# A change to a kernel

A Trainium2 kernel in raw Bass. Each change is traced through the code before it is run; then its result is given, and at the end why.

## The inputs

The reference program's inputs, by name, type and shape:

~~~text
x: float32 [16, 112, 256]
ctx_1024: float32 [16, 375, 256]
mask_Bx1xSxS2_ff1: float32 [16, 1, 112, 375]
g_xattn: float32 [2]
g_ffn: float32 [2]
L0_xattn_Wq: float32 [256, 1024]
L0_xattn_Wk: float32 [256, 1024]
L0_xattn_Wv: float32 [256, 1024]
L0_xattn_Wo: float32 [1024, 256]
L0_xattn_bo: float32 [256]
L0_ffn_w_gate: float32 [768, 256]
L0_ffn_w_up: float32 [768, 256]
L0_ffn_w_down: float32 [256, 768]
L1_xattn_wq_w: float32 [256, 256]
L1_xattn_wq_b: float32 [256]
L1_xattn_wk_w: float32 [256, 256]
L1_xattn_wk_b: float32 [256]
L1_xattn_wv_w: float32 [256, 256]
L1_xattn_wv_b: float32 [256]
L1_xattn_wo_w: float32 [256, 256]
L1_xattn_wo_b: float32 [256]
L1_ffn_norm_weight: float32 [256]
L1_ffn_router_w: float32 [8, 256]
L1_ffn_sw1: float32 [256, 1024]
L1_ffn_sb1: float32 [1024]
L1_ffn_sw2: float32 [1024, 256]
L1_ffn_sb2: float32 [256]
L1_ffn_ew1: float32 [8, 256, 1024]
L1_ffn_eb1: float32 [8, 1024]
L1_ffn_ew2: float32 [8, 1024, 256]
L1_ffn_eb2: float32 [8, 256]
~~~

## The kernel

This version passes the check below. Parts that the changes do not touch are left out, as marked.

~~~python
import concourse.bass as bass
from concourse import mybir
from contextlib import ExitStack
F32 = mybir.dt.float32
F16 = mybir.dt.float16
U32 = mybir.dt.uint32
I32 = mybir.dt.int32
ALU = mybir.AluOpType
ACT = mybir.ActivationFunctionType
AX = mybir.AxisListType
B, S, D, NC = 16, 112, 256, 375
T = B * S
# ... lines 13 to 21 left out
HC1 = FF1 // 128
E = 8
MAXT = (2 * T + E * 127) // 128
PACK = 7
NPACK = (MAXT + PACK - 1) // PACK
# ... lines 27 to 29 left out
XR = 3
QBLK = 32
TG = 4
NG = B // TG
GW = TG * S
NP = H // 2
WS = 32.0
# ... lines 37 to 39 left out
def wait(eng, sem, n):
    if not (isinstance(n, int) and n <= 0):
        eng.wait_ge(sem, n)
class Chain:
    def __init__(self, eng, sem):
        self.eng, self.sem, self.n = eng, sem, 0
# ... lines 46 to 49 left out
def make_allocators(nc, ctx):
    def sb(name, shape, dt=F32):
        return ctx.enter_context(nc.sbuf_tensor(name, shape, dt))
    def ps(name, shape, dt=F32):
        return ctx.enter_context(nc.psum_tensor(name, shape, dt))
    def sem(name):
        return ctx.enter_context(nc.semaphore(name))
# ... lines 57 to 63 left out
def setup_phase(nc, A, x_res, ident32, ident16, gates, x_in, g_in):
    with ExitStack() as ctx:
        sb, ps, sem = make_allocators(nc, ctx)
# ... lines 67 to 81 left out
def norm_phase(nc, tag, x_res, ident32, xh, xl, n_out=None, rms_w=None, quant=None, weights=((), 0), start=None,
               quantiser=None):
    with ExitStack() as ctx:
        sb, ps, sem = make_allocators(nc, ctx)
# ... lines 86 to 99 left out
        scaled, w_hi, w_lo, rms_in, tanh_done = (sem(f"{tag}_{n}") for n in (
# ... lines 101 to 189 left out
        def _(act):
            def split(i):
# ... lines 192 to 196 left out
                nc.scalar.activation(hi, st, ACT.Copy).then_inc(w_hi, 1)
# ... lines 198 to 219 left out
        def _(pe):
            for j in range(NG * KD):
                g, k = j // KD, j % KD
                pe.wait_ge(xn_ready, TG * (g + 1))
# ... lines 224 to 240 left out
def attention0_phase(nc, A, x_res, xh, xl, ident32, tanh_g, ctx16, start):
    SC = float(DH0) ** -0.5 / (WS * WS)
    PW = 384
    with ExitStack() as ctx:
        sb, ps, sem = make_allocators(nc, ctx)
# ... lines 246 to 256 left out
        gate = sb("a0_gate", [S, 1])
# ... lines 258 to 267 left out
        on = sb("a0_on", [S, IN0])
# ... lines 269 to 276 left out
        (ctx_in, bo_in, zeroed, ctx_hi, ctx_lo, scored, max_ready, exp_done,
         p_transposed, pt_hi, pt_lo, pv_done, job_done, job_hi, job_lo,
         o_ready, chain, bo_scaled, bo_added, ctx_kept) = (sem(f"a0_{n}") for n in names)
# ... lines 280 to 302 left out
        def _(sp):
            sp.dma_start(ctx32[:], A["ctxT"][:, :, 0:NC].rearrange("k p n -> p k n")).then_inc(ctx_in, 16)
            sp.dma_start(bo[:], A["L0_xattn_bo"].partition_broadcast(S)).then_inc(bo_in, 16)
            for b in range(B):
                sp.wait_ge(ctx_lo, b + 1)
# ... lines 308 to 310 left out
                wait(sp, ctx_kept, 16 * b)
                sp.dma_start(ctx16[b], cx[:, b % 2, :, :, :].rearrange("p a k n -> p (a k n)")).then_inc(ctx_kept, 16)
            sp.wait_ge(ctx_kept, 16 * B)
        @block.tensor
        def _(pe):
# ... lines 316 to 343 left out
            def job(name, b):
                i = NUMBER[name, b]
                wait(pe, job_lo, i - 1)
# ... lines 347 to 355 left out
            def scores(g):
                b, p = divmod(g, NP)
                pe.wait_ge(job_lo, max(NUMBER[f"K{p}", b], NUMBER[f"Q{p // 4}", b]) + 1)
                wait(pe, exp_done, 2 * g)
# ... lines 360 to 367 left out
            def transposes(g):
                for i in range(2):
                    pe.wait_ge(exp_done, 2 * g + i + 1)
                    wait(pe, pt_lo, 2 * (g - 1) + i + 1)
# ... lines 372 to 375 left out
            def weighted_values(g):
                b, p = divmod(g, NP)
                for i in range(2):
                    h = 2 * p + i
                    pe.wait_ge(pt_lo, 2 * g + i + 1)
                    if h == 0:
                        pe.wait_ge(job_lo, NUMBER["V02", b] + 1)
                        wait(pe, o_ready, 2 * b - 1)
                    if h == 8:
                        pe.wait_ge(job_lo, NUMBER["V12", b] + 1)
                        wait(pe, o_ready, 2 * b)
# ... lines 387 to 407 left out
        def _(act):
# ... lines 409 to 425 left out
            def exponentials(g):
                for i in range(2):
                    act.wait_ge(max_ready, 2 * g + i + 1)
                    h = 2 * (g % NP) + i
                    nc.scalar.activation(p32[:, g % 2, i, 0:NC], ps_s[0:S, i, 0:NC], ACT.Exp,
                                         bias=nb[:, g % 2, i:i + 1], scale=SC,
                                         accum_out=rsum[:, h:h + 1]).then_inc(exp_done, 1)
            def transposed_high(g):
                for i in range(2):
                    act.wait_ge(p_transposed, 2 * g + i + 1)
                    wait(act, pv_done, 2 * (g - 2) + i + 1)
# ... lines 437 to 471 left out
        def _(dve):
# ... lines 473 to 499 left out
            def maxima(g):
                for i in range(2):
                    dve.wait_ge(scored, 2 * g + i + 1)
                    wait(dve, max_ready, 2 * (g - 1) + i + 1)
# ... lines 504 to 510 left out
            def normalise(g):
                b, half = g // NP, (g % NP) // 4
# ... lines 513 to 516 left out
                nc.vector.tensor_tensor(
                    on[:, 512 * half:512 * half + 512].rearrange("p (h d) -> p h d", h=8),
                    ps_o[0:S, half, :].rearrange("p (h d) -> p h d", h=8),
                    rinv[:, hh].unsqueeze(2).to_broadcast([S, 8, DH0]), ALU.mult).then_inc(o_ready, 1)
# ... lines 521 to 541 left out
def feed_forward0_phase(nc, A, x_res, xh, xl, ident32, tanh_g):
    with ExitStack() as ctx:
        sb, ps, sem = make_allocators(nc, ctx)
# ... lines 545 to 552 left out
        gate = sb("f0_gate", [S, 1])
# ... lines 554 to 562 left out
        (job_done, copied, reduced, mx_part, mx_all, chain, scal, g_rounded, g_int, sig_done, u_rounded, t_done,
         g2_rounded, w_done, o_rounded, o_split, down_done, x_done,
         sig_raw, g2_int, o_hi) = (sem(f"f0_{n}") for n in names)
# ... lines 566 to 569 left out
        def _(pe):
            def group(g):
                for j in range(NJ):
                    w, o = (wup, wgt)[j // OC0], j % OC0
                    wait(pe, copied, g * NJ + (j - 5))
# ... lines 575 to 581 left out
            for t in range(B):
# ... lines 583 to 590 left out
                mm.then_inc(down_done, 1)
# ... lines 592 to 600 left out
        def _(act):
# ... lines 602 to 624 left out
            for g in range(NG):
# ... lines 626 to 629 left out
                nc.scalar.activation(oh[:, g, :, :], G[:, :, cc], ACT.Identity, bias=m_neg[:]).then_inc(o_hi, 1)
# ... lines 631 to 650 left out
        def add_down(dve, g):
            for t in range(g * TG, (g + 1) * TG):
                dve.wait_ge(down_done, t + 1)
# ... lines 654 to 656 left out
        def _(dve):
# ... lines 658 to 666 left out
            dve.wait_ge(reduced, 2 * NG)
# ... lines 668 to 685 left out
            nc.vector.tensor_reduce(mx[:, 2:3], omx[:, 0, :], AX.X, ALU.max).then_inc(mx_part, 1)
# ... lines 687 to 698 left out
            nc.vector.tensor_reduce(mx[:, 3:4], omx[:, 1, :], AX.X, ALU.max).then_inc(mx_part, 1)
# ... lines 700 to 712 left out
class WeightQuantiser:
    NAMES = ("L0_ffn_w_up", "L0_ffn_w_gate", "L0_ffn_w_down")
    def __init__(self, nc, A, wup, wgt, wdn, ident32):
        self.nc, self.A, self.out, self.ident32 = nc, A, (wup, wgt, wdn), ident32
    def allocate(self, sb, ps, sem):
# ... lines 718 to 724 left out
        self.w_in = [sem(f"qw_w_in{m}") for m in range(3)]
        (self.chain, self.scales, self.divided, self.rounded, self.whole, self.ready, self.transposed, self.hi_done,
         self.lo_done) = (sem(f"qw_{n}") for n in ("chain", "scales", "divided", "rounded", "whole", "ready",
# ... lines 728 to 779 left out
    def transpose(self, pe):
        for n, (m, k, c0, srcs) in enumerate(self.groups):
            pe.wait_ge(self.ready, m + 1)
            wait(pe, self.lo_done, n - 3)
# ... lines 784 to 800 left out
def attention1_phase(nc, A, x_res, xh, xl, ident32, ident16, tanh_g, ctx16, out, kept):
    SC = float(DH1) ** -0.5 / (WS * WS)
# ... lines 803 to 807 left out
    with ExitStack() as ctx:
        sb, ps, sem = make_allocators(nc, ctx)
# ... lines 810 to 815 left out
        bias = sb("a1_bias", [128, 3, KD])
        bias_q = sb("a1_bias_q", [128, 2, KD])
        bo, bo_g = sb("a1_bo", [S, D]), sb("a1_bo_g", [S, D])
        gate = sb("a1_gate", [S, 1])
# ... lines 820 to 832 left out
        on = sb("a1_on", [S, D])
# ... lines 834 to 842 left out
        (small_in, zeroed, own_made, scored, masked, max_ready, exp_done, p_transposed, pt_hi, hi_taken, pt_lo,
         pv_done, job_done, q_masked, job_hi, job_lo, o_ready, chain, bias_ready, bo_scaled,
         bo_added) = (sem(f"a1_{n}") for n in names)
        ctx_in = [sem(f"a1_ctx_in{i}") for i in range(2)]
        mask_in = [sem(f"a1_mask_in{i}") for i in range(2)]
# ... lines 848 to 867 left out
        def _(sp):
            def load(b):
                if b >= 2:
                    sp.wait_ge(job_done, NUMBER["V1", b - 2] + 1)
                sp.dma_start(cx[:, b % 2, :, :, :].rearrange("p a k n -> p (a k n)"), ctx16[b]
                             ).then_inc(ctx_in[b % 2], 16)
                wait(sp, masked, NP * (b - 1))
                sp.dma_start(maskt[:, b % 2, :], A["mask"][b]).then_inc(mask_in[b % 2], 16)
            sp.dma_start(bias_in[:], A["L1_qkv_bT"]).then_inc(small_in, 16)
            load(0)
            sp.dma_start(bo[:], A["L1_xattn_wo_b"].partition_broadcast(S)).then_inc(small_in, 16)
            def keep(b):
                sp.wait_ge(job_lo, NUMBER["W", b] + 1)
                sp.dma_start(out[b], x_res[:, b, :]).then_inc(kept, 16)
# ... lines 882 to 888 left out
        def _(pe):
            def job(name, b):
                i, c = NUMBER[name, b], b % 2
                wait(pe, job_lo, i)
# ... lines 893 to 922 left out
            def scores(g):
                b, p = divmod(g, NP)
                c, half = b % 2, p // 4
                pe.wait_ge(job_lo, max(NUMBER[f"K{half}", b], NUMBER["Q", b]) + 1)
                wait(pe, masked, g)
                for n, (q, k) in enumerate(((qh, kh), (qh, kl), (ql, kh))):
                    for i in range(2):
                        r = 2 * (p % 4 // 2) + i
                        rows = slice(32 * r, 32 * r + 32)
# ... lines 932 to 935 left out
            def transposes(g):
                wait(pe, pt_lo, g - 1)
# ... lines 938 to 950 left out
            def weighted_values(g):
# ... lines 952 to 954 left out
                if p == 0:
                    pe.wait_ge(job_lo, NUMBER["V0", b] + 1)
                    wait(pe, o_ready, b)
# ... lines 958 to 979 left out
        def _(act):
            def high(name, b):
# ... lines 982 to 993 left out
                elif name == "Q":
                    for par in range(2):
                        for k in range(KD):
                            nc.scalar.activation(q32[:, par, k, :], ps_j[:, k * S:(k + 1) * S], ACT.Identity,
                                                 bias=bias_q[:, par, k:k + 1], scale=own[:, par:par + 1]
# ... lines 999 to 1001 left out
                else:
                    for k in range(KD):
                        last = nc.scalar.activation(oth[:, k, :], ps_j[:, k * S:(k + 1) * S], ACT.Identity,
                                                    bias=bias[:, 2, k:k + 1])
                    last.then_inc(job_hi, 1)
            def exponentials(g):
                for i in range(2):
                    act.wait_ge(max_ready, 2 * g + i + 1)
                    nc.scalar.activation(p32[:, g % 2, i, 0:NC], s2[:, g % 2, i, :], ACT.Exp,
                                         bias=nb[:, g % 2, i:i + 1], scale=-1.0).then_inc(exp_done, 1)
            def transposed(g):
                return ps_t[0:KV, 2 * (g % 2):2 * (g % 2) + 2, 0:NKV * S].rearrange("p i (t s) -> p i t s", t=NKV)
            def probabilities_high(g):
                act.wait_ge(p_transposed, g + 1)
                wait(act, pv_done, g - 1)
# ... lines 1017 to 1021 left out
            nc.scalar.mul(bias[:], bias_in[:], WS).then_inc(bias_ready, 1)
# ... lines 1023 to 1052 left out
        def _(dve):
# ... lines 1054 to 1085 left out
            def maxima(g):
# ... lines 1087 to 1090 left out
                wait(dve, max_ready, 2 * (g - 1))
                r = g % 2
                nc.vector.tensor_tensor(s1[:, r], ps_s[0:S, :, 0:NC],
                                        maskt[:, b % 2:b % 2 + 1, :].to_broadcast([S, 2, NC]), ALU.mult
                                        ).then_inc(masked, 1)
                dve.wait_ge(masked, g + 1)
                link(nc.vector.tensor_scalar(fill[:, r], s1[:, r], 0.0, FILL, ALU.is_equal, ALU.mult))
                wait(dve, exp_done, 2 * (g - 1))
# ... lines 1099 to 1104 left out
            def normalise(b):
# ... lines 1106 to 1108 left out
                nc.vector.tensor_tensor(on[:].rearrange("p (h d) -> p h d", h=H), o[:, :, 0:DH1],
                                        rinv[:].unsqueeze(2).to_broadcast([S, H, DH1]), ALU.mult).then_inc(o_ready, 1)
            dve.wait_ge(bias_ready, 1)
            dve.wait_ge(own_made, 6)
            for par in range(2):
                nc.vector.tensor_scalar(bias_q[:, par, :], bias[:, 0, :], own[:, par:par + 1], None, ALU.mult
                                        ).then_inc(bias_ready, 1)
            nc.vector.tensor_scalar(bo_g[:], bo[:], tanh_g[0:S, 1:2], None, ALU.mult).then_inc(bo_scaled, 1)
            link(nc.vector.tensor_scalar(gate[:], tanh_g[0:S, 1:2], 1.0 / (WS * WS), None, ALU.mult))
            dve.wait_ge(zeroed, CONSTS)
            for name, b in FIRST:
                low(name, b)
            for g in range(SLOTS):
                if g < G:
                    maxima(g)
                for name, b in slot_job(g):
                    low(name, b)
# ... lines 1126 to 1132 stand in the diff
    with ExitStack() as ctx:
        sb, ps, sem = make_allocators(nc, ctx)
        norm = x_all[0:S]
        where = norm[:].rearrange("p t d -> p (t d)").bitcast(F16)
        at_row = where[:, 0:2 * B * 128].rearrange("p (n r) -> p n r", r=128)
        at_tile = where[:, 2 * B * 128:2 * B * (128 + 3 * MAXT)].rearrange("p (n a m) -> p n a m", a=3, m=MAXT)
# ... lines 1139 to 1148 left out
        num_e, num_t = sb("m_num_e", [128, E]), sb("m_num_t", [128, MAXT])
# ... lines 1150 to 1153 left out
        part16 = sb("m_part16", [S, 2, 2, B], F16)
        pos_tile, pos_row = sb("m_pos_tile", [S, 2, B]), sb("m_pos_row", [S, 2, B], F16)
        token, lane = sb("m_token", [S, 2, B], F16), sb("m_lane", [S, 128], F16)
        found_token, unfilled = sb("m_found_token", [128, MAXT]), sb("m_unfilled", [128, MAXT])
        tile_hot = sb("m_tile_hot", [128, MAXT, E])
        wts, tmp = sb("m_wts", [S, B, E]), sb("m_tmp", [S, B, E])
        before, ones = sb("m_before", [S, 128], F16), sb("m_ones", [S, 128], F16)
        sums = sb("m_sums", [128, 2, B, E])
        count = sb("m_count", [128, B, E])
        tiles, ends, base = sb("m_tiles", [128, E]), sb("m_ends", [128, 2, E]), sb("m_base", [128, E])
        slot, pos = sb("m_slot", [S, B, E]), sb("m_pos", [S, 2, B])
# ... lines 1165 to 1196 stand in the diff
        block = ctx.enter_context(nc.Block())
        def source(c):
            return (E if c < 4 else c // 4 - 1), c % 4
        def place(part, c):
            e, q = source(c)
            e = SHARED if e == E else e
            if q < KD:
                return w1[part][q][:, e, :]
            return w2[:, e, 4 * (q - KD):4 * (q - KD) + 4, part, :]
# ... lines 1206 to 1213 left out
        def _(sp):
            sp.dma_start(nw[:], A["norm_wT"]).then_inc(small_in, 16)
            sp.dma_start(rw32[:], A["router_wT"]).then_inc(small_in, 16)
            sp.dma_start(b2_32, A["b2"]).then_inc(small_in, 16)
            sp.dma_start(b1[:], A["b1T"]).then_inc(small_in, 16)
            def store_rows(g):
                if g < NG // 2:
                    sp.wait_ge(normed, TG * (g + 1))
                else:
                    sp.wait_ge(normed_act, TG * (g + 1 - NG // 2))
                sp.dma_start(rows.rearrange("(t p) d -> p t d", p=S)[:, g * TG:(g + 1) * TG], norm[:, g * TG:(g + 1) * TG]
                             ).then_inc(rows_out, 16)
            for c in range(NW):
                if c in (3, 4):
                    store_rows(2 * (c - 3))
                    store_rows(2 * (c - 3) + 1)
# ... lines 1230 to 1236 stand in the diff
            pool.wait_ge(numbered, 1)
            nc.gpsimd.affine_select(out=before[:], in_=before[:], compare_op=ALU.is_gt, fill=0.0, base=0,
                                    pattern=[[1, 128]], channel_multiplier=-1).then_inc(consts, 1)
            nc.gpsimd.memset(ones[:], 1.0).then_inc(consts, 1)
            nc.gpsimd.iota(num_e[:], pattern=[[1, E]], base=0, channel_multiplier=0,
                           allow_small_or_imprecise_dtypes=True).then_inc(consts, 1)
            nc.gpsimd.iota(num_t[:], pattern=[[1, MAXT]], base=0, channel_multiplier=0,
                           allow_small_or_imprecise_dtypes=True).then_inc(consts, 1)
            nc.gpsimd.memset(wT[:, 1], 0.0).then_inc(consts, 1)
            nc.gpsimd.memset(wT[:, 0], 1.0).then_inc(consts, 1)
            nc.gpsimd.iota(token[:], pattern=[[0, 2], [S, B]], base=1, channel_multiplier=1,
                           allow_small_or_imprecise_dtypes=True).then_inc(consts, 1)
# ... lines 1249 to 1273 stand in the diff
        @block.tensor
        def _(pe):
            def transpose(g):
                if g < 2:
                    pe.wait_ge(normed, TG * (g + 1))
                else:
                    pe.wait_ge(normed_act, TG * (g - 1))
                for k in range(KD):
                    j = g * KD + k
                    wait(pe, x_lo, j - 3)
                    for i in range(TG):
                        mm = nc.tensor.transpose(p2[:, j % 4, i * S:(i + 1) * S],
                                                 norm[:, g * TG + i, k * 128:(k + 1) * 128], ident32[0:S, 0:S])
                    mm.then_inc(x_transposed, 1)
            def route():
                pe.wait_ge(rw_ready, 1)
                pe.wait_ge(x_lo, NG * KD)
# ... lines 1291 to 1298 left out
            def rank():
                pe.wait_ge(consts, 8)
                pe.wait_ge(both_ready, 1)
                for i, m in enumerate((before, ones)):
# ... lines 1303 to 1305 left out
            def move_weights():
                pe.wait_ge(wts_ready, 1)
                pe.wait_ge(chain, COUNTED)
                for g in range(NG):
                    wait(pe, wt_lo, g - 1)
                    for i in range(TG):
                        mm = nc.tensor.transpose(px[0:E, g % 2, i * S:(i + 1) * S], wts[:, g * TG + i, :],
                                                 ident32[0:S, 0:S])
                    mm.then_inc(wt_moved, 1)
            def find():
                pe.wait_ge(wt_lo, NG)
                pe.wait_ge(tiles_placed, 3)
                for n in range(2 * B):
                    pe.wait_ge(rows_placed, n // B + 1)
# ... lines 1320 to 1322 left out
                mm.then_inc(located, 1)
            def up(n):
                g, j = divmod(n, HC1)
                pe.wait_ge(x_lo, KD * (g + 1))
                if n == 0:
                    pe.wait_ge(w_lo, KD)
                wait(pe, relu_done, n - 1)
                jj = slice(j * 128, (j + 1) * 128)
                products(nc, p1[:, n % 2, 0:GW], [
                    (w1[0][k][:, SHARED, jj], w1[1][k][:, SHARED, jj], xh[:, k, g * GW:(g + 1) * GW],
                     xl[:, k, g * GW:(g + 1) * GW]) for k in range(KD)]).then_inc(up_done, 1)
            def second(n):
                g, j = divmod(n, HC1)
                if n == 0:
                    pe.wait_ge(x_lo, NG * KD)
                    pe.wait_ge(w_lo, 4)
                if j == 0:
                    wait(pe, added, g * TG)
                pe.wait_ge(h_lo, n + 1)
# ... lines 1342 to 1353 left out
                mm.then_inc(down_done, 1)
# ... lines 1355 to 1370 left out
        def _(act):
            def split(c):
                act.wait_ge(arrived[c % LB], 16 * (c // LB + 1))
                if c >= NW - 4 + KD:
                    act.wait_ge(down_done, STEPS)
                elif c >= NW - 4:
                    act.wait_ge(up_done, STEPS)
                nc.scalar.activation(place(0, c), staged(c), ACT.Copy, scale=scale_of(c)).then_inc(w_hi, 1)
            def high_x(g):
                for k in range(KD):
                    j = g * KD + k
                    act.wait_ge(x_transposed, j + 1)
                    nc.scalar.activation(xh[:, k, g * GW:(g + 1) * GW], p2[:, j % 4, 0:GW], ACT.Copy).then_inc(x_hi, 1)
            def hidden(n):
                j = n % HC1
                act.wait_ge(up_done, n + 1)
                wait(act, h_lo, n - 1)
                nc.scalar.activation(h32[:, n % 2, :], p1[:, n % 2, 0:GW], ACT.Relu, bias=b1[:, E, j:j + 1],
                                     scale=1.0 / WS).then_inc(relu_done, 1)
                act.wait_ge(relu_done, n + 1)
                wait(act, down_done, n - RING + 1)
                nc.scalar.activation(hh[:, n % RING, :], h32[:, n % 2, :], ACT.Copy).then_inc(h_hi, 1)
# ... lines 1393 to 1403 left out
            nc.scalar.activation(b2[:, 0], b2_32, ACT.Copy, scale=WS).then_inc(b2_hi, 1)
            act.wait_ge(scale_ready, 1)
            act.wait_ge(kept, 16 * B)
# ... lines 1407 to 1420 left out
            for n in range(3, STEPS):
# ... lines 1422 to 1424 left out
                if n == MOVE_AT:
                    act.wait_ge(consts, 8)
                    for g in range(NG):
                        act.wait_ge(wt_moved, g + 1)
                        nc.scalar.activation(wT[0:E, 0, g * TG:(g + 1) * TG, :].rearrange("p t s -> p (t s)"),
# ... lines 1430 to 1433 left out
        def _(dve):
            def split(c):
                dve.wait_ge(w_hi, c + 1)
                nc.vector.scalar_tensor_tensor(out=place(1, c), in0=staged(c), scalar=scale_of(c), in1=place(0, c),
                                               op0=ALU.mult, op1=ALU.subtract).then_inc(w_lo, 1)
            def low_x(g):
                for k in range(KD):
                    j = g * KD + k
                    dve.wait_ge(x_hi, j + 1)
                    nc.vector.tensor_tensor(xl[:, k, g * GW:(g + 1) * GW], p2[:, j % 4, 0:GW],
                                            xh[:, k, g * GW:(g + 1) * GW], ALU.subtract).then_inc(x_lo, 1)
            def low(n):
                dve.wait_ge(h_hi, n + 1)
                nc.vector.tensor_tensor(hl[:, n % RING, :], h32[:, n % 2, :], hh[:, n % RING, :], ALU.subtract
# ... lines 1448 to 1456 stand in the diff
                    nc.vector.tensor_tensor(wT[0:E, 1, g * TG:(g + 1) * TG, :].rearrange("p t s -> p (t s)"),
                                            px[0:E, g % 2, 0:GW],
                                            wT[0:E, 0, g * TG:(g + 1) * TG, :].rearrange("p t s -> p (t s)"),
                                            ALU.subtract).then_inc(wt_lo, 1)
            stat = Chain(dve, stat_chain)
            link = Chain(dve, chain)
            bias = Chain(dve, bias_chain)
# ... lines 1464 to 1491 left out
            nc.vector.scalar_tensor_tensor(out=b2[:, 1], in0=b2_32, scalar=WS, in1=b2[:, 0], op0=ALU.mult,
# ... lines 1493 to 1498 left out
            dve.wait_ge(kept, 16 * B)
# ... lines 1500 to 1507 left out
            nc.vector.tensor_scalar(gate[:], tanh_g[0:S, 3:4], 1.0 / WS, None, ALU.mult).then_inc(gate_made, 1)
# ... lines 1509 to 1557 left out
            assert link.n == COUNTED + 3
# ... lines 1559 to 1573 left out
            link(nc.vector.scalar_tensor_tensor(out=slot[:], in0=base[0:S].unsqueeze(1).to_broadcast([S, B, E]),
# ... lines 1575 to 1578 left out
            for i in range(2):
                link(nc.vector.tensor_tensor(tmp[:], hot[:, i], slot[:], ALU.mult))
                link(nc.vector.tensor_reduce(pos[:, i], tmp[:], AX.X, ALU.add))
# ... lines 1582 to 1584 left out
            nc.vector.scalar_tensor_tensor(out=pos_row[:], in0=pos_tile[:], scalar=-128.0, in1=pos[:], op0=ALU.mult,
                                           op1=ALU.add).then_inc(parts_ready, 1)
            low(9)
            dve.wait_ge(rows_out, 16 * NG)
            dve.wait_ge(x_transposed, NG * KD)
            dve.wait_ge(parts_ready, 1)
# ... lines 1591 to 1600 stand in the diff
            dve.wait_ge(gate_made, 1)
            for n in range(10, STEPS + LAG + 1):
                if n < STEPS:
                    low(n)
                for c in CHUNKS.get(n, ()):
# ... lines 1606 to 1619 stand in the diff
                    bias(nc.vector.tensor_copy(share[:], px[:, 1, MAXT:2 * MAXT]))
                    nc.vector.tensor_scalar(pick[:], found_token[:], -1.0, 0.0, ALU.add, ALU.max).then_inc(index_ready, 1)
                    bias(nc.vector.tensor_tensor(share[:], share[:], px[:, 1, 2 * MAXT:3 * MAXT], ALU.add))
                    nc.vector.tensor_scalar(share[:], share[:], tanh_g[:, 3:4], 1.0 / WS, ALU.mult, ALU.mult)
# ... lines 1624 to 1637 stand in the diff
        sb, ps, sem = make_allocators(nc, ctx)
        xth, xtl = sb("e_xth", [128, 2, D], F16), sb("e_xtl", [128, 2, D], F16)
        h32 = sb("e_h32", [128, 4, 512])
        hh, hl = sb("e_hh", [128, HR, FF1], F16), sb("e_hl", [128, HR, FF1], F16)
        y, half = sb("e_y", [128, YR, D]), sb("e_half", [128, 2, D])
        px = ps("e_px", [128, 2, 512])
        p1 = ps("e_p1", [128, 4, 512])
        p2 = ps("e_p2", [128, 2, 512])
        names = ("x_transposed", "x_hi", "x_lo", "up_done", "relu_done", "h_hi", "h_lo", "down_done", "half_ready",
                 "y_ready", "y_out")
        (x_transposed, x_hi, x_lo, up_done, relu_done, h_hi, h_lo, down_done, half_ready, y_ready,
         y_out) = (sem(f"e_{n}") for n in names)
        block = ctx.enter_context(nc.Block())
        @block.sync
        def _(sp):
            sp.wait_ge(y_out, 16 * MAXT)
        @block.tensor
        def _(pe):
            experts = [pe.snap(pe.value_load(tile_expert[0:1, n:n + 1], min_val=0, max_val=8 ** PACK - 1))
                       for n in range(NPACK)]
            w1f = [[w1[part][k][:].rearrange("p e n -> p (e n)") for k in range(KD)] for part in range(2)]
            w2f = w2[:].rearrange("p e j a n -> p (e j a n)")
            at1, at2, pair = {}, {}, {}
            def expert(i):
                e = pe.snap(experts[i // PACK] // 8 ** (i % PACK) % 8)
                at1[i], at2[i] = pe.snap(e * FF1), pe.snap(e * (HC1 * 2 * D))
            def transpose(i):
                pe.wait_ge(xt_in[i % XR], 16 * (i // XR + 1))
                wait(pe, x_lo, i - 1)
                for k in range(KD):
                    mm = nc.tensor.transpose(px[:, i % 2, k * 128:(k + 1) * 128],
                                             xt32[:, i % XR, k * 128:(k + 1) * 128], ident32[:])
                mm.then_inc(x_transposed, 1)
            def up(i, j):
                if j == 0:
                    pe.wait_ge(x_lo, i + 1)
                if j % 4 == 0:
                    wait(pe, relu_done, HC1 * (i - 2) + j + 4)
# ... lines 1676 to 1680 left out
                if j % 4 == 3:
                    mm.then_inc(up_done, 1)
            def down(i, j):
                if j == 0:
                    wait(pe, y_ready, i - 1)
                if j % 4 == 0:
                    pe.wait_ge(h_lo, 2 * i + j // 4 + 1)
# ... lines 1688 to 1690 left out
            def down_low(i, j):
                mm = nc.tensor.matmul(p2[:, i % 2, 0:D], hl[:, i % HR, j * 128:(j + 1) * 128], pair[i, j][:, 0:D],
                                      start=False, stop=(j == HC1 - 1))
                if j == HC1 - 1:
                    mm.then_inc(down_done, 1)
# ... lines 1696 to 1710 left out
        def _(act):
            def split_x(i):
                act.wait_ge(x_transposed, i + 1)
                wait(act, up_done, 2 * (i - 1))
                nc.scalar.activation(xth[:, i % 2, :], px[:, i % 2, 0:D], ACT.Copy).then_inc(x_hi, 1)
            def relu(i, j):
                c = j // 4
                if j % 4 == 0:
                    act.wait_ge(up_done, 2 * i + c + 1)
                    wait(act, h_lo, 2 * (i - 2) + c + 1)
                nc.scalar.activation(h32[:, 2 * (i % 2) + c, (j % 4) * 128:(j % 4 + 1) * 128],
                                     p1[:, 2 * (i % 2) + c, (j % 4) * 128:(j % 4 + 1) * 128], ACT.Relu,
                                     bias=tile_b1[:, i, j:j + 1], scale=1.0 / WS).then_inc(relu_done, 1)
            def high(i, c):
                act.wait_ge(relu_done, HC1 * i + 4 * c + 4)
                wait(act, down_done, i - HR + 1)
                nc.scalar.activation(hh[:, i % HR, c * 512:(c + 1) * 512], h32[:, 2 * (i % 2) + c, :], ACT.Copy
                                     ).then_inc(h_hi, 1)
# ... lines 1729 to 1740 left out
        def _(dve):
# ... lines 1742 to 1745 left out
            def low(i, c):
                dve.wait_ge(h_hi, 2 * i + c + 1)
                wait(dve, down_done, i - HR + 1)
                nc.vector.tensor_tensor(hl[:, i % HR, c * 512:(c + 1) * 512], h32[:, 2 * (i % 2) + c, :],
                                        hh[:, i % HR, c * 512:(c + 1) * 512], ALU.subtract).then_inc(h_lo, 1)
            def low_half(i):
                dve.wait_ge(down_done, i + 1)
                wait(dve, y_ready, i - 1)
                nc.vector.tensor_scalar(half[:, i % 2, :], p2[:, i % 2, D:2 * D], share[:, i:i + 1], None, ALU.mult
                                        ).then_inc(half_ready, 1)
            def result(i):
                dve.wait_ge(half_ready, i + 1)
                wait(dve, y_out, 16 * (i - YR + 1))
                nc.vector.scalar_tensor_tensor(out=y[:, i % YR, :], in0=p2[:, i % 2, 0:D], scalar=share[:, i:i + 1],
                                               in1=half[:, i % 2, :], op0=ALU.mult, op1=ALU.add).then_inc(y_ready, 1)
# ... lines 1761 to 1772 left out
        @block.gpsimd
        def _(pool):
            def gather(i):
                pool.wait_ge(x_transposed, i - XR + 1)
                nc.gpsimd.indirect_dma_start(xt32[:, i % XR, :], None, rows,
# ... lines 1778 to 1783 stand in the diff
                pool.wait_ge(y_ready, i + 1)
                wait(pool, y_out, 16 * i)
                nc.gpsimd.indirect_dma_start(out.rearrange("t p d -> (t p) d"),
                                             bass.IndirectOffsetOnAxis(target[:, i:i + 1], 0), y[:, i % YR, :], None,
                                             bounds_check=T - 1, oob_is_err=False, compute_op=ALU.add
                                             ).then_inc(y_out, 16)
def moe_phase(nc, A, x_all, xh, xl, ident32, tanh_g, rows, out, kept):
    with ExitStack() as ctx:
        sb, ps, sem = make_allocators(nc, ctx)
        tile_expert = sb("tile_expert", [1, NPACK], I32)
# ... lines 1794 to 1806 stand in the diff
        x_all = sb("x_res", [128, B, D])
        x_res = x_all[0:S]
        ident32, ident16 = sb("ident32", [128, 128]), sb("ident16", [128, 128], F16)
        gates, tanh_g = sb("gates", [128, 4]), sb("tanh_g", [128, 4])
        xh, xl = sb("xh", [128, KD, T], F16), sb("xl", [128, KD, T], F16)
        rows = nc.dram_tensor("normed_rows", (T, D), F32, kind="Internal").ap()
        ctx16 = nc.dram_tensor("ctx16", (B, 128, 2 * KD * NC), F16, kind="Internal").ap()
        x_in, g_in, kept = sem("x_in"), sem("g_in"), sem("kept")
        setup_phase(nc, A, x_res, ident32, ident16, gates, x_in, g_in)
        attention0_phase(nc, A, x_res, xh, xl, ident32, tanh_g, ctx16, (x_in, g_in, gates, tanh_g))
        feed_forward0_phase(nc, A, x_res, xh, xl, ident32, tanh_g)
        attention1_phase(nc, A, x_res, xh, xl, ident32, ident16, tanh_g, ctx16, out, kept)
        clear_semaphores(nc)
        moe_phase(nc, A, x_all, xh, xl, ident32, tanh_g, rows, out, kept)
def lay_out(inputs, np):
# ... lines 1822 to 1830 left out
    w1 = np.concatenate([g["L1_ffn_ew1"], g["L1_ffn_sw1"][None]]).reshape(E + 1, KD, 128, FF1)
    w2 = np.concatenate([g["L1_ffn_ew2"], g["L1_ffn_sw2"][None]]).reshape(E + 1, HC1, 128, D)
    a["w"] = np.concatenate([w.transpose(0, 2, 1, 3).reshape(E + 1, 128, -1) for w in (w1, w2)], axis=2)
    a["norm_wT"] = g["L1_ffn_norm_weight"].reshape(KD, 128).T
    a["b1T"] = np.concatenate([g["L1_ffn_eb1"], g["L1_ffn_sb1"][None]]).reshape(E + 1, HC1, 128).transpose(2, 0, 1)
# ... lines 1836 to 1856 left out
~~~

## The check

Each version is built for the chip and then run in the instruction-level simulator with its race detector on. The run must end, and the outputs must be finite and agree with the reference within bounds. A version can fail by a data race, a semaphore race, a deadlock, NaN or inf, wrong values, a read of memory that it has not written, or a refusal by the build. The simulator fills memory that was never written with NaN and refuses most reads of bytes that still belong to an earlier tile.

## Change 1, to the kernel above

~~~diff
--- before.py
+++ after.py
@@ -1126,7 +1126,7 @@
                 if 0 <= g - 2 < G and (g - 2) % NP == NP - 1:
                     normalise((g - 2) // NP)
 def moe_front_phase(nc, A, x_all, xh, xl, ident32, tanh_g, w1, w2, tile_expert, tile_b1, pick, share, target, xt32,
-                    xt_in, rows, out, kept):
+                    xt_in, rows, out, kept, y, stored):
     LAG, RING = 3, 4
     NW = 4 * (E + 1)
     SHARED = E - 1
@@ -1165,32 +1165,30 @@
         tile_ex = sb("m_tile_ex", [128, MAXT])
         digit, packed = sb("m_digit", [1, MAXT]), sb("m_packed", [1, NPACK])
         b1 = sb("m_b1", [128, E + 1, HC1])
-        reach = sb("m_reach", [128, MAXT, E - 1])[:]
-        bsel = x_all[:].rearrange("p t d -> p (t d)")[:, XR * D:XR * D + MAXT * HC1 * E].rearrange(
-            "p (m j e) -> p m j e", j=HC1, e=E)
+        bsel = sb("m_bsel", [128, MAXT, E])[:]
+        reach = bsel[:, :, 0:E - 1]
         gate = sb("m_gate", [S, 1])
         h32 = sb("m_h32", [128, 2, GW])
         hh, hl = sb("m_hh", [128, RING, GW], F16), sb("m_hl", [128, RING, GW], F16)
-        y = sb("m_y", [S, TG, D])
-        b2_32 = y[0:E + 1, 0, :]
+        b2_32 = y[0][0:E + 1, 0, :]
         p1 = ps("m_p1", [128, 2, 512])
         p2 = ps("m_p2", [128, TG, 512])
         px = ps("m_px", [128, 2, 512])
         names = ("consts", "small_in", "stat_chain", "var_ready", "std_ready", "scale_ready", "normed", "normed_act",
                  "nw_ready", "rw_hi", "rw_ready", "x_transposed", "x_hi", "x_lo", "logits", "summed", "exp_done",
                  "chain", "both_ready", "ranked", "wts_ready", "wt_moved", "wt_hi", "wt_lo", "b2_hi", "b2_ready",
-                 "parts_ready", "rows_placed", "tiles_placed", "located", "index_ready", "rows_out", "tile_hot_ready", "bias_made",
+                 "parts_ready", "rows_placed", "tiles_placed", "located", "index_ready", "rows_out",
                  "numbered", "w_hi", "w_lo", "up_done", "relu_done", "h_hi", "h_lo",
-                 "down_done", "bias_chain", "added", "gate_made", "stored")
+                 "down_done", "bias_chain", "added", "gate_made")
         (consts, small_in, stat_chain, var_ready, std_ready, scale_ready, normed, normed_act, nw_ready, rw_hi,
          rw_ready, x_transposed, x_hi, x_lo, logits, summed, exp_done, chain, both_ready, ranked, wts_ready,
          wt_moved, wt_hi, wt_lo, b2_hi, b2_ready, parts_ready, rows_placed, tiles_placed, located, index_ready,
-         rows_out, tile_hot_ready, bias_made, numbered, w_hi, w_lo, up_done, relu_done,
-         h_hi, h_lo, down_done, bias_chain, added, gate_made, stored) = (sem(f"m_{n}") for n in names)
+         rows_out, numbered, w_hi, w_lo, up_done, relu_done,
+         h_hi, h_lo, down_done, bias_chain, added, gate_made) = (sem(f"m_{n}") for n in names)
         arrived = [sem(f"m_w_in{i}") for i in range(LB)]
         NSMALL = 16 * 4
         STEPS = NG * HC1
-        RANK_AT, MOVE_AT, FIND_AT, COUNTED = 5, 8, 12, 15
+        RANK_AT, MOVE_AT, FIND_AT, COUNTED = 5, 8, 14, 15
         CHUNKS = {4: [4], 6: [5], 8: [6], STEPS: [29], STEPS + 1: [30], STEPS + 2: [31], STEPS + 3: [32, 33]}
         CHUNKS.update({n: [n - 3] for n in range(10, STEPS)})
         HALF = B // 2
@@ -1230,7 +1228,6 @@
                 wait(sp, w_lo, c - LB + 1)
                 e, q = source(c)
                 sp.dma_start(stage[:, c % LB, :], A["w"][e][:, q * CH:(q + 1) * CH]).then_inc(arrived[c % LB], 16)
-            sp.wait_ge(stored, 16 * NG)
         @block.gpsimd
         def _(pool):
             nc.gpsimd.memset(before[:], 1.0).then_inc(numbered, 1)
@@ -1249,25 +1246,17 @@
             nc.gpsimd.iota(lane[:], pattern=[[1, 128]], base=0, channel_multiplier=0,
                            allow_small_or_imprecise_dtypes=True).then_inc(consts, 1)
             pool.wait_ge(rows_out, 16 * NG)
+            def add_shared(g):
+                pool.wait_ge(added, TG * (g + 1))
+                nc.gpsimd.dma_start(out[g * TG:(g + 1) * TG].rearrange("t p d -> p t d"), y[g % 2], accum_op=ALU.add
+                                    ).then_inc(stored[g % 2], 16)
+            add_shared(0)
             pool.wait_ge(index_ready, 1)
             pool.wait_ge(located, 1)
             for i in range(XR):
                 nc.gpsimd.indirect_dma_start(xt32[:, i, :], None, rows,
                                              bass.IndirectOffsetOnAxis(pick[:, i:i + 1], 0)).then_inc(xt_in[i], 16)
-            def add_shared(g):
-                pool.wait_ge(added, TG * (g + 1))
-                nc.gpsimd.dma_start(out[g * TG:(g + 1) * TG].rearrange("t p d -> p t d"), y[:], accum_op=ALU.add
-                                    ).then_inc(stored, 16)
-            pool.wait_ge(tile_hot_ready, 1)
-            nc.gpsimd.tensor_tensor(bsel, tile_hot[:].unsqueeze(2).to_broadcast([128, MAXT, HC1, E]),
-                                    b1[:, 0:E, :].rearrange("p e j -> p j e").unsqueeze(1).to_broadcast(
-                                        [128, MAXT, HC1, E]), ALU.mult).then_inc(bias_made, 1)
-            for i, half in enumerate((4, 2, 1)):
-                pool.wait_ge(bias_made, i + 1)
-                nc.gpsimd.tensor_tensor(bsel[:, :, :, 0:half] if half > 1 else tile_b1[:].unsqueeze(3),
-                                        bsel[:, :, :, 0:half], bsel[:, :, :, half:2 * half], ALU.add
-                                        ).then_inc(bias_made, 1)
-            for g in range(NG):
+            for g in range(1, NG):
                 add_shared(g)
             for i in range(XR):
                 pool.wait_ge(xt_in[i], 16)
@@ -1448,9 +1437,9 @@
                                         ).then_inc(h_lo, 1)
             def add(g):
                 dve.wait_ge(down_done, g * HC1 + HC1)
-                wait(dve, stored, 16 * g)
+                wait(dve, stored[g % 2], 16 * (g // 2))
                 for i in range(TG):
-                    nc.vector.tensor_scalar(y[:, i, :], p2[0:S, i, 0:D], gate[:], None, ALU.mult).then_inc(added, 1)
+                    nc.vector.tensor_scalar(y[g % 2][:, i, :], p2[0:S, i, 0:D], gate[:], None, ALU.mult).then_inc(added, 1)
             def move_low():
                 for g in range(NG):
                     dve.wait_ge(wt_hi, g + 1)
@@ -1591,10 +1580,10 @@
             link(nc.vector.tensor_tensor(at_tile[:, :, 0], num_t[0:S].unsqueeze(1).to_broadcast([S, 2 * B, MAXT]),
                                          pos_tile[:].rearrange("p i t -> p (i t)").unsqueeze(2).to_broadcast(
                                              [S, 2 * B, MAXT]), ALU.is_equal))
-            for a, value in ((1, part16[:, 0]), (2, part16[:, 1]), (0, token[:])):
+            def place_tile(a, value):
                 nc.vector.tensor_tensor(at_tile[:, :, a], at_tile[:, :, 0], value.rearrange("p i t -> p (i t)").unsqueeze(
                     2).to_broadcast([S, 2 * B, MAXT]), ALU.mult).then_inc(tiles_placed, 1)
-            for i in range(2):
+            def place_row(i):
                 nc.vector.tensor_tensor(at_row[:, i * B:(i + 1) * B, :], lane[:].unsqueeze(1).to_broadcast([S, B, 128]),
                                         pos_row[:, i, :].unsqueeze(2).to_broadcast([S, B, 128]), ALU.is_equal
                                         ).then_inc(rows_placed, 1)
@@ -1606,14 +1595,20 @@
                     split(c)
                 if n % HC1 == LAG and n > LAG:
                     add(n // HC1 - 1)
+                if n == 10:
+                    place_tile(1, part16[:, 0])
+                    place_tile(2, part16[:, 1])
                 if n == 11:
+                    place_tile(0, token[:])
+                if n in (12, 13):
+                    place_row(n - 12)
+                if n == FIND_AT + 2:
                     bias(nc.vector.tensor_tensor(reach, num_t[:].unsqueeze(2).to_broadcast([128, MAXT, E - 1]),
                                                  run[:, 0:E - 1].unsqueeze(1).to_broadcast([128, MAXT, E - 1]),
                                                  ALU.is_ge))
                     bias(nc.vector.tensor_reduce(tile_ex[:], reach, AX.X, ALU.add))
-                    nc.vector.tensor_tensor(tile_hot[:], num_e[:].unsqueeze(1).to_broadcast([128, MAXT, E]),
-                                            tile_ex[:].unsqueeze(2).to_broadcast([128, MAXT, E]), ALU.is_equal
-                                            ).then_inc(tile_hot_ready, 1)
+                    bias(nc.vector.tensor_tensor(tile_hot[:], num_e[:].unsqueeze(1).to_broadcast([128, MAXT, E]),
+                                                 tile_ex[:].unsqueeze(2).to_broadcast([128, MAXT, E]), ALU.is_equal))
                 if n == FIND_AT + 1:
                     dve.wait_ge(located, 1)
                     bias(nc.vector.tensor_copy(found_token[:], px[:, 1, 0:MAXT]))
@@ -1624,14 +1619,19 @@
                     bias(nc.vector.tensor_scalar(unfilled[:], found_token[:], 0.0, float(T + 1), ALU.is_equal, ALU.mult))
                     nc.vector.scalar_tensor_tensor(out=target[:], in0=found_token[:], scalar=-1.0, in1=unfilled[:],
                                                    op0=ALU.add, op1=ALU.add)
-                if n == FIND_AT + 2:
+                if n == FIND_AT + 3:
                     bias(nc.vector.tensor_tensor(digit[:], digit[:], tile_ex[0:1, :], ALU.mult))
                     bias(nc.vector.tensor_reduce(packed[:], digit[:].rearrange("p (a b) -> p a b", b=PACK), AX.X,
                                                  ALU.add))
                     nc.vector.tensor_copy(tile_expert[:], packed[:])
+                j = n - FIND_AT - 4
+                if 0 <= j < HC1:
+                    bias(nc.vector.tensor_tensor(bsel, tile_hot[:],
+                                                 b1[:, 0:E, j].unsqueeze(1).to_broadcast([128, MAXT, E]), ALU.mult))
+                    bias(nc.vector.tensor_reduce(tile_b1[:, :, j], bsel, AX.X, ALU.add))
             for c in range(NW - 2, NW):
                 split(c)
-def routed_experts_phase(nc, w1, w2, tile_expert, tile_b1, pick, share, target, xt32, xt_in, rows, out, ident32):
+def routed_experts_phase(nc, w1, w2, tile_expert, tile_b1, pick, share, target, xt32, xt_in, rows, out, stored, ident32):
     HR, YR = 3, 3
     LAG = 2
     with ExitStack() as ctx:
@@ -1778,6 +1778,8 @@
                                              bass.IndirectOffsetOnAxis(pick[:, i:i + 1], 0)).then_inc(xt_in[i % XR], 16)
             for i in range(XR, XR + LAG):
                 gather(i)
+            for landed in stored:
+                pool.wait_ge(landed, 16 * (NG // 2))
             for i in range(MAXT):
                 if i + XR + LAG < MAXT:
                     gather(i + XR + LAG)
@@ -1794,13 +1796,14 @@
         tile_b1 = sb("tile_b1", [128, MAXT, HC1])
         pick, target = sb("tile_pick", [128, MAXT], U32), sb("tile_target", [128, MAXT], U32)
         share = sb("tile_share", [128, MAXT])
+        y, stored = (sb("m_y", [S, TG, D])[:], x_all[0:S, XR:XR + TG, :]), [sem(f"m_stored{i}") for i in range(2)]
         xt32 = x_all[:, 0:XR, :]
         xt_in = [sem(f"tile_x_in{i}") for i in range(XR)]
         w1 = [[sb(f"w1{part}{k}", [128, E, FF1], F16) for k in range(KD)] for part in ("h", "l")]
         w2 = sb("w2", [128, E, HC1, 2, D], F16)
         moe_front_phase(nc, A, x_all, xh, xl, ident32, tanh_g, w1, w2, tile_expert, tile_b1, pick, share, target, xt32,
-                        xt_in, rows, out, kept)
-        routed_experts_phase(nc, w1, w2, tile_expert, tile_b1, pick, share, target, xt32, xt_in, rows, out, ident32)
+                        xt_in, rows, out, kept, y, stored)
+        routed_experts_phase(nc, w1, w2, tile_expert, tile_b1, pick, share, target, xt32, xt_in, rows, out, stored, ident32)
 def program(nc, A, out):
     with ExitStack() as ctx:
         sb, ps, sem = make_allocators(nc, ctx)
~~~

### Trace

1. The hunks in order.
 - Signature of `moe_front_phase`: takes `y, stored` as arguments.
 - Allocation: `bsel` becomes its own SBUF buffer [128, MAXT, E] and `reach` a view of its first 7 columns. The private `y` goes and `b2_32` views `y[0]`. `tile_hot_ready`, `bias_made` and the single `stored` are dropped. FIND_AT goes 12 -> 14.
 - SP: the final wait on `stored` is removed.
 - Pool: `add_shared(0)` moves before the gathers, the expert bias arithmetic is removed, and `stored[g % 2]` is used.
 - DVE `add`: writes `y[g % 2]`.
 - DVE placement: `place_tile` and `place_row` become functions called at n = 10 to 13.
 - DVE loop: `reach`/`tile_ex`/`tile_hot` move to n = 16 and the packed digits to n = 17. The bias sums run at n = 18 onward.
 - Routed phase: takes `stored`; Pool waits on both semaphores before scattering.
 - `moe_phase`: `y` is a pair, `m_y` and `x_all[0:S, XR:XR+TG, :]`, with two semaphores.

2. Constants. T = 1792 and MAXT = (3584 + 1016)//128 = 35. NG = 4. The printed expert loop has two chunks of four per tile (`h_lo, 2 * i + j // 4 + 1`), so HC1 = 8, FF1 = 1024 and STEPS = 32. The DVE loop runs n = 10..35. `add(g)` runs at n = 11, 19, 27, 35.

3. Does `y[1]` overlap live data? A row of `x_all` is 16*256*4 = 16384 bytes. `xt32` is bytes 0..3072 and `y[1]` is 3072..7168. `at_row` is 2*16*128 fp16, bytes 0..8192. `at_tile` is 32*3*35 fp16, bytes 8192..14912. So `y[1]` lies on `at_row`, which PE reads in `find()`. The first write is `add(1)` at n = 19. At n = 15 the same DVE queue passes `dve.wait_ge(located, 1)`, and `located` is incremented by the last find matmul. The Trainium skill's TensorE page states that MATMULs start and complete in program order, so every earlier read of `at_row` is over. The last `at_row` write, `place_row(1)` at n = 13, is also before it on DVE.

4. Earlier contents of those bytes: normed rows, read by the row stores and the transposes. `dve.wait_ge(rows_out, 16 * NG)` and `dve.wait_ge(x_transposed, NG * KD)` stand before any `at_tile` or `at_row` write. The gathers fill bytes 0..3072 only, disjoint from `y[1]`, and still wait `located`. No conflict.

5. Do two semaphores count right? g = 0, 2 use `stored[0]`; g = 1, 3 use `stored[1]`. `wait(dve, stored[g % 2], 16 * (g // 2))` gives 0, 0, 16, 16. At `add(2)` only DMA 0 can have raised `stored[0]`, since DMA 2 needs `added` >= 12. At `add(3)` only DMA 1 can have raised `stored[1]`. One DMA is in flight per semaphore, so 16 means it has landed. This avoids the shared-semaphore hazard on the skill's DMA page.

6. Removed SP wait: who now orders DMAs 2 and 3 against the routed scatters, which accumulate into the same `out` rows? `for landed in stored: pool.wait_ge(landed, 16 * (NG // 2))` waits 32 on both before the first scatter. `m_y` and `x_all` outlive the front block, and the routed gathers write only tokens 0..2 of `x_all`. The routed `e_y` is separate storage.

7. Initial `out` contents: `dve.wait_ge(kept, 16 * B)` precedes every `add`, and Pool waits on `added`, so the accumulations follow the plain stores.

8. `b2_32` inside `y[0]`: the first overwrite is `add(0)` at n = 11. DVE reads `b2_32` itself before the loop, for `b2[:, 1]`, with `b2[:, 0]` as an operand, so ACT's read must precede it; the wait itself is left out, and `add(0)` had the same overwrite at the same step before. `add(0)` also waits `down_done`.

9. Could Pool's new order hang? `add_shared(0)` waits `added` >= 4, given at n = 11. This needs `down_done` >= 8 and no gather. Then `index_ready` and `located` come at n = 15. `add(1)` at n = 19 needs nothing from Pool. `add(2)` needs DMA 0, already issued. `add(3)` needs DMA 1, issued after `added` >= 8. No cycle.

10. Could PE's `find` hang? It needs three tiles and two rows. `place_tile(1)` and `(2)` run at n = 10, `place_tile(0)` at 11, the rows at 12 and 13. DVE n = 13 needs `low(13)`, hence `up(13)` on PE, and chunk 10. The PE loop calling `find` is left out; if it calls at step FIND_AT = 14, everything DVE needs through n = 13 comes from PE steps at most 13. DVE's wait for `located` at n = 15 is one step later. A call keyed to FIND_AT therefore has no cycle.

11. In-place placement. At n = 10 the two products read `at_tile[:, :, 0]`, made by a `link` op. At n = 11 `place_tile(0, token[:])` overwrites that column with the same elementwise pattern. The earlier readers precede it in DVE's queue, with no wait between. `part16` is covered by `dve.wait_ge(parts_ready, 1)` in the printed lines. `token` was read by the same engine at the earlier position.

12. `reach`, `tile_ex`, `tile_hot` at n = 16. Each is now a `bias(...)` op; the chain helper's body is left out, but existing code depends on it in the same way for dependent `share` and `packed` ops. `reach` writes bsel[:, :, 0:7], shape [128, 35, 7], matching the broadcast operands. `tile_ex` is complete before n = 17 reads `tile_ex[0:1, :]`. No consumer of `tile_ex` remains at n = 11 to 15.

13. Bias sums: j = n - 18, so n = 18 gives j = 0, n = 22 gives 4, n = 25 gives 7, all within 35. `b1[:, 0:E, j]` is [128, 8], broadcast to [128, 35, 8], equal to `tile_hot`. The reduce gives [128, 35] into `tile_b1[:, :, j]`. All 8 columns get written. The one-hot sum equals the selected bias, as the Pool tree gave. Each product waits for the previous reduce, so rewriting `bsel` is safe. All operands are SBUF fp32 starting at partition 0, so the different-quadrant hang does not apply.

14. Has `b1` landed for DVE? ACT's `hidden` uses `b1` as bias before `h_hi`, and `low(18)` waits `h_hi` >= 19. DVE is thus behind ACT's use; ACT's own `small_in` wait is in left-out lines.

15. Does `tile_b1` reach the routed ACT? The front block ends between, as for `share` and `tile_expert`, and the last reduce is waited on by the chain.

16. Removed semaphores: `tile_hot_ready` and `bias_made` had their waits only in the removed Pool block, and the name list and tuple both drop them with `stored`. Signature and call orders agree: `kept, y, stored` and `out, stored, ident32`.

17. Space. In front, `bsel` is 1120 bytes against 980 for `reach`, a growth of 140; `y` merely moves outward. The total has left-out terms. The routed phase gains 4096 bytes. There w1 and w2 take 131072, `x_all` 16384, xh/xl 14336, the expert buffers 27648, and about 6.5 KiB the rest: about 196000 against about 212,800. It fits.

18. Weighing. The riskiest new access is `add(1)` writing `y[1]` over `at_row`; `dve.wait_ge(located, 1)` at n = 15 closes it. The shared-expert DMAs are covered by the routed Pool waits. What remains is 140 bytes of front space and the unseen PE loop. No fault was found, so a pass is forecast.

Verdict before the run: it passes the check (chance of passing: 88 in 100).

### Result

The version passed the check.

## Why change 1 passed

A near version failed with a semaphore race:

~~~text
SemaphoreRace: DVE (I-25181) waits for semaphore $234 m_stored >= 16, which can be met by Pool (I-23502) (incremented it to 16) and also by Pool (I-23515) (incremented it to 32): on hardware the wait may pass after either.
~~~

From that version to this one:

~~~diff
--- before.py
+++ after.py
@@ -1250,5 +1250,5 @@
                 pool.wait_ge(added, TG * (g + 1))
                 nc.gpsimd.dma_start(out[g * TG:(g + 1) * TG].rearrange("t p d -> p t d"), y[g % 2], accum_op=ALU.add
-                                    ).then_inc(stored, 16)
+                                    ).then_inc(stored[g % 2], 16)
             add_shared(0)
             pool.wait_ge(index_ready, 1)
@@ -1438,5 +1438,5 @@
             def add(g):
                 dve.wait_ge(down_done, g * HC1 + HC1)
-                wait(dve, stored, 16 * (g - 1))
+                wait(dve, stored[g % 2], 16 * (g // 2))
                 for i in range(TG):
                     nc.vector.tensor_scalar(y[g % 2][:, i, :], p2[0:S, i, 0:D], gate[:], None, ALU.mult).then_inc(added, 1)
@@ -1779,5 +1779,6 @@
             for i in range(XR, XR + LAG):
                 gather(i)
-            pool.wait_ge(stored, 16 * NG)
+            for landed in stored:
+                pool.wait_ge(landed, 16 * (NG // 2))
             for i in range(MAXT):
                 if i + XR + LAG < MAXT:
@@ -1796,5 +1797,5 @@
         pick, target = sb("tile_pick", [128, MAXT], U32), sb("tile_target", [128, MAXT], U32)
         share = sb("tile_share", [128, MAXT])
-        y, stored = (sb("m_y", [S, TG, D])[:], x_all[0:S, XR:XR + TG, :]), sem("m_stored")
+        y, stored = (sb("m_y", [S, TG, D])[:], x_all[0:S, XR:XR + TG, :]), [sem(f"m_stored{i}") for i in range(2)]
         xt32 = x_all[:, 0:XR, :]
         xt_in = [sem(f"tile_x_in{i}") for i in range(XR)]
~~~

The place most easily broken is the alternation of the two `y` buffers. `add(2)` overwrites `y[0]`, which the DMA of `add_shared(0)` reads, while the DMA of `add_shared(1)` may also be in flight: Pool issues it once `added` reaches 8, without waiting for DMA 0.

`.then_inc(stored[g % 2], 16)` and `wait(dve, stored[g % 2], 16 * (g // 2))` keep it right. The waits for g = 0 to 3 are 0, 0, 16, 16. At `add(2)` only DMA 0 can have raised `stored[0]`, since DMA 2 needs `added` >= 12. At `add(3)` only DMA 1 can have raised `stored[1]`.

The near version had one `m_stored` and `wait(dve, stored, 16 * (g - 1))`, which is 16 at `add(2)`. Its message says DVE's wait for 16 can be met by Pool I-23502 (to 16) and also by I-23515 (to 32); these are likely DMAs 0 and 1. The deciding rule comes from that message. The Trainium skill's DMA page agrees: with two DMAs in flight on one semaphore, the later one's early engine completions can fill the count, so each in-flight slot needs its own semaphore. On a chip, `y[0]` could then be overwritten while still being read (not run).

The trace in hindsight. The forecast was right. Step 5 decided it: "One DMA is in flight per semaphore, so 16 means it has landed" is the property the near version lacked, and 0, 0, 16, 16 recounts correctly. Step 3 also holds: `y[1]` is bytes 3072 to 7168, inside `at_row`, and DVE passes `located` at n = 15 before `add(1)` at n = 19.

Step 10 guessed the PE loop's call of `find`. Step 11 rested on the unseen writer of `part16`, and steps 12, 13 and 15 on the left-out body of the chain helper. Step 2 inferred HC1 = 8 from a printed loop. The pass settles for the simulator the doubts about that loop, front space and the `b1` arrival.

To carry over. When a single buffer fed to DMAs becomes two, check that two of those DMAs can now be in flight together; if so, and if a wait counts the one while the other's increment is ordered neither after that wait nor after the increments it counts, give each buffer its own semaphore and recount every wait per buffer.
